# Attention stage: full-height score stacks with blanked spare rows, and a new placement of the Pool engine's normalise, bias and residual work over the steps

A Trainium2 kernel in raw Bass, reviewed for correctness before it was run.

## The reference

~~~python
import numpy as np
import jax
import jax.numpy as jnp
def _softmax(x, axis=-1):
    return jax.nn.softmax(x, axis=axis)
def _gelu(x):
    return jax.nn.gelu(x, approximate=True)
def _silu(x):
    return jax.nn.silu(x)
def _sigmoid(x):
    return jax.nn.sigmoid(x)
def _layernorm(x, axis=-1, eps=1e-05):
    m = jnp.mean(x, axis=axis, keepdims=True)
    v = jnp.var(x, axis=axis, keepdims=True)
    return (x - m) / jnp.sqrt(v + eps)
def _scatter_add(tgt, idx, src, axis=0):
    return tgt.at[idx].add(src)
def _segment_sum(src, seg, n):
    return jax.ops.segment_sum(src, seg, n)
kernel_name = 'mk_adaln_d1_jaxref_r4_3edea1'
def setup_inputs(seed: int=0):
    np.random.seed(seed)
    _w = jnp.asarray
    def _L0_attn_setup():
        import jax, jax.numpy as jnp
        import numpy as np
        N_HEAD = 16
        W_SCALE = 0.02
        key = jax.random.key(seed)
        ks = jax.random.split(key, 9)
        B, T, C = (4, 512, 256)
        x = jax.random.normal(ks[0], (B, T, C), dtype=jnp.float32)
        def w(k):
            return jax.random.normal(k, (C, C), dtype=jnp.float32) * W_SCALE
        return {'x': x, 'Wq': w(ks[1]), 'bq': jnp.zeros((C,), jnp.float32), 'Wk': w(ks[2]), 'bk': jnp.zeros((C,), jnp.float32), 'Wv': w(ks[3]), 'bv': jnp.zeros((C,), jnp.float32), 'Wp': w(ks[4]), 'bp': jnp.zeros((C,), jnp.float32)}
    _L0_attn_in = _L0_attn_setup()
    def _L0_ffn_setup():
        import jax, jax.numpy as jnp
        import numpy as np
        DIM = 256
        DEPTH = 2
        HEADS = 8
        DIM_HEAD = 64
        WINDOW = 128
        INNER = HEADS * DIM_HEAD
        HID = int(DIM * 4 * 2 / 3)
        B, N = (2, 2048)
        QK_SCALE = 8.0
        def shift_token(t):
            t1, t2 = jnp.split(t, 2, axis=-1)
            t2 = jnp.pad(t2, ((0, 0), (1, 0), (0, 0)))[:, :-1]
            return jnp.concatenate([t1, t2], axis=-1)
        def l2norm(t):
            return t / jnp.clip(jnp.linalg.norm(t, axis=-1, keepdims=True), 1e-12)
        def rotate_half(x):
            x1, x2 = jnp.split(x, 2, axis=-1)
            return jnp.concatenate([-x2, x1], axis=-1)
        def rotary_xpos(q, k):
            n = q.shape[-2]
            half_idx = jnp.arange(0, DIM_HEAD, 2, dtype=jnp.float32)
            inv_freq = 1.0 / 10000.0 ** (half_idx / DIM_HEAD)
            t = jnp.arange(n, dtype=jnp.float32)
            freqs = t[:, None] * inv_freq[None, :]
            freqs = jnp.concatenate([freqs, freqs], axis=-1)
            base = (half_idx + 0.4 * DIM_HEAD) / (1.4 * DIM_HEAD)
            power = (t - n // 2) / float(WINDOW // 2)
            scale = base[None, :] ** power[:, None]
            scale = jnp.concatenate([scale, scale], axis=-1)
            cos, sin = (jnp.cos(freqs), jnp.sin(freqs))
            q = q * cos * scale + rotate_half(q) * sin * scale
            k = k * cos / scale + rotate_half(k) * sin / scale
            return (q, k)
        def local_attention(q, k, v):
            b, h, n, d = q.shape
            w = n // WINDOW
            bq = q.reshape(b, h, w, WINDOW, d) * QK_SCALE
            bk = k.reshape(b, h, w, WINDOW, d)
            bv = v.reshape(b, h, w, WINDOW, d)
            def look_around(t):
                p = jnp.pad(t, ((0, 0), (0, 0), (1, 0), (0, 0), (0, 0)))
                return jnp.concatenate([p[:, :, :w], p[:, :, 1:]], axis=3)
            bk, bv = (look_around(bk), look_around(bv))
            bt = jnp.arange(n).reshape(w, WINDOW)
            btp = jnp.pad(bt, ((1, 0), (0, 0)), constant_values=-1)
            btk = jnp.concatenate([btp[:w], btp[1:]], axis=1)
            sim = jnp.einsum('bhwid,bhwjd->bhwij', bq, bk)
            i = bt[:, :, None]
            j = btk[:, None, :]
            mask = (i < j) | (i > j + WINDOW) | (j == -1)
            sim = jnp.where(mask, -jnp.finfo(sim.dtype).max, sim)
            attn = jax.nn.softmax(sim, axis=-1)
            out = jnp.einsum('bhwij,bhwjd->bhwid', attn, bv)
            return out.reshape(b, h, n, d)
        def _layer(x, wqkv, qs, ksc, wo, lg, lb, w1, b1, w2, b2):
            b, n, _ = x.shape
            h = shift_token(x)
            qkv = h @ wqkv
            q, k, v = jnp.split(qkv, 3, axis=-1)
            to_heads = lambda t: t.reshape(b, n, HEADS, DIM_HEAD).transpose(0, 2, 1, 3)
            q, k, v = (to_heads(q), to_heads(k), to_heads(v))
            q = l2norm(q) * qs
            k = l2norm(k) * ksc
            q, k = rotary_xpos(q, k)
            o = local_attention(q, k, v)
            o = o.transpose(0, 2, 1, 3).reshape(b, n, INNER)
            x = x + o @ wo
            h = shift_token(x)
            mu = h.mean(-1, keepdims=True)
            var = h.var(-1, keepdims=True)
            h = (h - mu) / jnp.sqrt(var + 1e-05) * lg + lb
            h = h @ w1 + b1
            a, g = jnp.split(h, 2, axis=-1)
            h = a * jax.nn.gelu(g, approximate=False)
            x = x + h @ w2 + b2
            return x
        key = jax.random.key(seed)
        ks = jax.random.split(key, 6)
        return {'x': jax.random.normal(ks[0], (B, N, DIM), jnp.float32), 'wqkv': jax.random.normal(ks[1], (DEPTH, DIM, 3 * INNER), jnp.float32) * 0.02, 'q_scale': jnp.ones((DEPTH, DIM_HEAD), jnp.float32), 'k_scale': jnp.ones((DEPTH, DIM_HEAD), jnp.float32), 'wo': jax.random.normal(ks[2], (DEPTH, INNER, DIM), jnp.float32) * 0.02, 'ln_g': jnp.ones((DEPTH, DIM), jnp.float32), 'ln_b': jnp.zeros((DEPTH, DIM), jnp.float32), 'w1': jax.random.normal(ks[3], (DEPTH, DIM, 2 * HID), jnp.float32) * 0.02, 'b1': jnp.zeros((DEPTH, 2 * HID), jnp.float32), 'w2': jax.random.normal(ks[4], (DEPTH, HID, DIM), jnp.float32) * 0.02, 'b2': jnp.zeros((DEPTH, DIM), jnp.float32)}
    _L0_ffn_in = _L0_ffn_setup()
    _L0_c = _w((lambda *s: np.random.randn(*s).astype(np.float32) * 0.05)(8, 256))
    _L0_wmod = _w((lambda *s: np.random.randn(*s).astype(np.float32) * 0.05)(256, 6 * 256) * 256 ** (-0.5))
    _d = {'L0_attn_x': _L0_attn_in['x'], 'L0_attn_Wq': _L0_attn_in['Wq'], 'L0_attn_bq': _L0_attn_in['bq'], 'L0_attn_Wk': _L0_attn_in['Wk'], 'L0_attn_bk': _L0_attn_in['bk'], 'L0_attn_Wv': _L0_attn_in['Wv'], 'L0_attn_bv': _L0_attn_in['bv'], 'L0_attn_Wp': _L0_attn_in['Wp'], 'L0_attn_bp': _L0_attn_in['bp'], 'L0_ffn_wqkv': _L0_ffn_in['wqkv'], 'L0_ffn_q_scale': _L0_ffn_in['q_scale'], 'L0_ffn_k_scale': _L0_ffn_in['k_scale'], 'L0_ffn_wo': _L0_ffn_in['wo'], 'L0_ffn_ln_g': _L0_ffn_in['ln_g'], 'L0_ffn_ln_b': _L0_ffn_in['ln_b'], 'L0_ffn_w1': _L0_ffn_in['w1'], 'L0_ffn_b1': _L0_ffn_in['b1'], 'L0_ffn_w2': _L0_ffn_in['w2'], 'L0_ffn_b2': _L0_ffn_in['b2'], 'L0_c': _L0_c, 'L0_wmod': _L0_wmod}
    _x0 = _d['L0_attn_x']
    _d['L0_attn_x'] = jax.random.normal(jax.random.fold_in(jax.random.key(seed), 1), (8, 1024, 256), dtype=_x0.dtype)
    del _x0
    return _d
def reference(L0_attn_x, L0_attn_Wq, L0_attn_bq, L0_attn_Wk, L0_attn_bk, L0_attn_Wv, L0_attn_bv, L0_attn_Wp, L0_attn_bp, L0_ffn_wqkv, L0_ffn_q_scale, L0_ffn_k_scale, L0_ffn_wo, L0_ffn_ln_g, L0_ffn_ln_b, L0_ffn_w1, L0_ffn_b1, L0_ffn_w2, L0_ffn_b2, L0_c, L0_wmod):
    def _L0_attn_ref(x, Wq, bq, Wk, bk, Wv, bv, Wp, bp):
        import jax, jax.numpy as jnp
        import numpy as np
        N_HEAD = 16
        W_SCALE = 0.02
        B, T, C = x.shape
        H = N_HEAD
        d = C // H
        def heads(W, b):
            return (jnp.einsum('btc,cd->btd', x, W) + b).reshape(B, T, H, d).transpose(0, 2, 1, 3)
        q = heads(Wq, bq)
        k = heads(Wk, bk)
        v = heads(Wv, bv)
        scale = 1.0 / jnp.sqrt(jnp.asarray(d, x.dtype))
        att = jnp.einsum('bhtd,bhsd->bhts', q, k) * scale
        causal = jnp.tril(jnp.ones((T, T), dtype=bool))
        att = jnp.where(causal[None, None, :, :], att, jnp.asarray(-jnp.inf, att.dtype))
        att = jax.nn.softmax(att, axis=-1)
        y = jnp.einsum('bhts,bhsd->bhtd', att, v)
        y = y.transpose(0, 2, 1, 3).reshape(B, T, C)
        y = jnp.einsum('btc,cd->btd', y, Wp) + bp
        return y
    def _L0_ffn_ref(x, wqkv, q_scale, k_scale, wo, ln_g, ln_b, w1, b1, w2, b2):
        import jax, jax.numpy as jnp
        import numpy as np
        DIM = 256
        DEPTH = 2
        HEADS = 8
        DIM_HEAD = 64
        WINDOW = 128
        INNER = HEADS * DIM_HEAD
        HID = int(DIM * 4 * 2 / 3)
        B, N = (2, 2048)
        QK_SCALE = 8.0
        def shift_token(t):
            t1, t2 = jnp.split(t, 2, axis=-1)
            t2 = jnp.pad(t2, ((0, 0), (1, 0), (0, 0)))[:, :-1]
            return jnp.concatenate([t1, t2], axis=-1)
        def l2norm(t):
            return t / jnp.clip(jnp.linalg.norm(t, axis=-1, keepdims=True), 1e-12)
        def rotate_half(x):
            x1, x2 = jnp.split(x, 2, axis=-1)
            return jnp.concatenate([-x2, x1], axis=-1)
        def rotary_xpos(q, k):
            n = q.shape[-2]
            half_idx = jnp.arange(0, DIM_HEAD, 2, dtype=jnp.float32)
            inv_freq = 1.0 / 10000.0 ** (half_idx / DIM_HEAD)
            t = jnp.arange(n, dtype=jnp.float32)
            freqs = t[:, None] * inv_freq[None, :]
            freqs = jnp.concatenate([freqs, freqs], axis=-1)
            base = (half_idx + 0.4 * DIM_HEAD) / (1.4 * DIM_HEAD)
            power = (t - n // 2) / float(WINDOW // 2)
            scale = base[None, :] ** power[:, None]
            scale = jnp.concatenate([scale, scale], axis=-1)
            cos, sin = (jnp.cos(freqs), jnp.sin(freqs))
            q = q * cos * scale + rotate_half(q) * sin * scale
            k = k * cos / scale + rotate_half(k) * sin / scale
            return (q, k)
        def local_attention(q, k, v):
            b, h, n, d = q.shape
            w = n // WINDOW
            bq = q.reshape(b, h, w, WINDOW, d) * QK_SCALE
            bk = k.reshape(b, h, w, WINDOW, d)
            bv = v.reshape(b, h, w, WINDOW, d)
            def look_around(t):
                p = jnp.pad(t, ((0, 0), (0, 0), (1, 0), (0, 0), (0, 0)))
                return jnp.concatenate([p[:, :, :w], p[:, :, 1:]], axis=3)
            bk, bv = (look_around(bk), look_around(bv))
            bt = jnp.arange(n).reshape(w, WINDOW)
            btp = jnp.pad(bt, ((1, 0), (0, 0)), constant_values=-1)
            btk = jnp.concatenate([btp[:w], btp[1:]], axis=1)
            sim = jnp.einsum('bhwid,bhwjd->bhwij', bq, bk)
            i = bt[:, :, None]
            j = btk[:, None, :]
            mask = (i < j) | (i > j + WINDOW) | (j == -1)
            sim = jnp.where(mask, -jnp.finfo(sim.dtype).max, sim)
            attn = jax.nn.softmax(sim, axis=-1)
            out = jnp.einsum('bhwij,bhwjd->bhwid', attn, bv)
            return out.reshape(b, h, n, d)
        def _layer(x, wqkv, qs, ksc, wo, lg, lb, w1, b1, w2, b2):
            b, n, _ = x.shape
            h = shift_token(x)
            qkv = h @ wqkv
            q, k, v = jnp.split(qkv, 3, axis=-1)
            to_heads = lambda t: t.reshape(b, n, HEADS, DIM_HEAD).transpose(0, 2, 1, 3)
            q, k, v = (to_heads(q), to_heads(k), to_heads(v))
            q = l2norm(q) * qs
            k = l2norm(k) * ksc
            q, k = rotary_xpos(q, k)
            o = local_attention(q, k, v)
            o = o.transpose(0, 2, 1, 3).reshape(b, n, INNER)
            x = x + o @ wo
            h = shift_token(x)
            mu = h.mean(-1, keepdims=True)
            var = h.var(-1, keepdims=True)
            h = (h - mu) / jnp.sqrt(var + 1e-05) * lg + lb
            h = h @ w1 + b1
            a, g = jnp.split(h, 2, axis=-1)
            h = a * jax.nn.gelu(g, approximate=False)
            x = x + h @ w2 + b2
            return x
        for l in range(DEPTH):
            x = _layer(x, wqkv[l], q_scale[l], k_scale[l], wo[l], ln_g[l], ln_b[l], w1[l], b1[l], w2[l], b2[l])
        return x
    x = L0_attn_x
    mod = (_silu(L0_c) @ L0_wmod).reshape(L0_c.shape[0], 6, 1, -1)
    sa, ca, ga, sb, cb, gb = (mod[:, 0], mod[:, 1], mod[:, 2], mod[:, 3], mod[:, 4], mod[:, 5])
    ga = (2 * (ga >= 0) - 1) * jnp.maximum(jnp.abs(ga), 0.25)
    gb = (2 * (gb >= 0) - 1) * jnp.maximum(jnp.abs(gb), 0.25)
    h = _layernorm(x, axis=-1) * (1 + ca) + sa
    x = x + ga * _L0_attn_ref(h, L0_attn_Wq, L0_attn_bq, L0_attn_Wk, L0_attn_bk, L0_attn_Wv, L0_attn_bv, L0_attn_Wp, L0_attn_bp)
    h = _layernorm(x, axis=-1) * (1 + cb) + sb
    x = x + gb * _L0_ffn_ref(h, L0_ffn_wqkv, L0_ffn_q_scale, L0_ffn_k_scale, L0_ffn_wo, L0_ffn_ln_g, L0_ffn_ln_b, L0_ffn_w1, L0_ffn_b1, L0_ffn_w2, L0_ffn_b2)
    return x
_drawn_inputs = setup_inputs
def setup_inputs(seed=0):
    import zlib
    import numpy as np
    out = dict(_drawn_inputs(seed))
    spreads = {'L0_attn_bq': (0.0, 0.8),
     'L0_attn_bk': (0.0, 2.0),
     'L0_attn_bv': (0.0, 0.8),
     'L0_attn_bp': (0.0, 0.317),
     'L0_ffn_q_scale': (1.0, 0.6),
     'L0_ffn_k_scale': (1.0, 0.6),
     'L0_ffn_ln_g': (1.0, 0.6),
     'L0_ffn_ln_b': (0.0, 0.8),
     'L0_ffn_b1': (0.0, 0.8),
     'L0_ffn_b2': (0.0, 0.746)}
    factors = {'L0_attn_Wq': 8.0,
     'L0_attn_Wk': 8.0,
     'L0_attn_Wv': 8.0,
     'L0_attn_Wp': 6.661,
     'L0_ffn_wqkv': 6.849,
     'L0_ffn_wo': 6.74,
     'L0_ffn_w1': 4.769,
     'L0_ffn_w2': 4.75}
    for name, (base, spread) in spreads.items():
        noise = np.random.default_rng([zlib.crc32(name.encode()), seed]).standard_normal(out[name].shape)
        drawn = base * np.exp(spread * noise) if base else spread * noise
        out[name] = jnp.asarray(drawn.astype(out[name].dtype))
    for name, factor in factors.items():
        out[name] = (out[name] * factor).astype(out[name].dtype)
    return out
~~~

## The kernel before

This version passed the check below.

Parts that the change does not touch are left out, as marked.

~~~python
from contextlib import ExitStack
import numpy as np
import concourse.bass as bass
from concourse import mybir
F32 = mybir.dt.float32
F32R = mybir.dt.float32r
BF16 = mybir.dt.bfloat16
I32 = mybir.dt.int32
ALU = mybir.AluOpType
ACT = mybir.ActivationFunctionType
AX = mybir.AxisListType
P = 128
B, T, C = 8, 1024, 256
TB = T // P
CK = C // P
NMOD = 6
LN_EPS = 1e-5
MASKED = -1e30
H1, D1 = 16, C // 16
G1 = H1 // 4
TERMS_Q = (0, 0, 1)
TERMS_K = (0, 1, 0)
KROWS = len(TERMS_Q) * D1
MROWS = KROWS + 2
VW = 32
NENG = 5
def clear(nc, sems):
    with nc.Block() as block:
        @block.sync
        def _(sp):
            for s in sems[0::NENG]:
                sp.sem_clear(s)
        @block.gpsimd
        def _(pool):
            for s in sems[1::NENG]:
                pool.sem_clear(s)
        @block.scalar
        def _(act):
            for s in sems[2::NENG]:
# ... lines 40 to 76 left out
class Signal:
    def __init__(self, sems, nc, name, per, by=1):
        self.sem, self.per, self.by, self.seen = sems.enter_context(nc.semaphore(name)), per, by, 0
        sems.signals.append(self)
    def at(self, i, n):
        return i * (self.per * self.by) + ((self.per + n) * self.by + 1)
    def before(self, i, n):
        return self.at(i, n - self.per)
class Chain(Signal):
# ... lines 86 to 101 left out
def modulation_stage(nc, sems, c_in, wmod, mod_dram):
    with ExitStack() as ctx:
        sb = lambda name, shape, dt=F32: ctx.enter_context(nc.sbuf_tensor(name, shape, dt))
        ps = lambda name, shape, dt=F32: ctx.enter_context(nc.psum_tensor(name, shape, dt))
# ... lines 106 to 116 left out
        loaded = sems.enter_context(nc.semaphore("m_loaded"))
        w_loaded = sems.enter_context(nc.semaphore("m_w_loaded"))
        ident_made = sems.enter_context(nc.semaphore("m_ident_made"))
        exp_done = sems.enter_context(nc.semaphore("m_exp_done"))
        turned = sems.enter_context(nc.semaphore("m_turned"))
        silu_done = sems.enter_context(nc.semaphore("m_silu_done"))
        silu_t_done = sems.enter_context(nc.semaphore("m_silu_t_done"))
        product = sems.enter_context(nc.semaphore("m_product"))
        rows_done = sems.enter_context(nc.semaphore("m_rows_done"))
        stored = sems.enter_context(nc.semaphore("m_stored"))
# ... lines 127 to 161 left out
        def _(dve):
            steps.start(dve, 0)
            dve.wait_ge(exp_done, 1)
            steps.step(dve.tensor_scalar(grown[:, :], grown[:, :], 1.0, None, ALU.add))
            steps.step(dve.reciprocal(grown[:, :], grown[:, :]))
            dve.tensor_tensor(silu[:, :], cond[:, :], grown[:, :], ALU.mult).then_inc(silu_done, 1)
# ... lines 168 to 172 left out
            scales, gates = mod[:, 1:5:3, :], mod[:, 2:6:3, :]
            steps.step(dve.tensor_scalar(scales, scales, 1.0, None, ALU.add))
            steps.step(dve.scalar_tensor_tensor(out=size[:, :, :], in0=gates, scalar=-1.0, in1=gates,
                                                op0=ALU.mult, op1=ALU.max))
            steps.step(dve.tensor_scalar(size[:, :, :], size[:, :, :], 0.25, None, ALU.max))
            steps.step(dve.tensor_scalar(sign[:, :, :], gates, 0.0, 2.0, ALU.is_ge, ALU.mult))
            steps.step(dve.tensor_scalar(sign[:, :, :], sign[:, :, :], 1.0, None, ALU.subtract))
            steps.step(dve.tensor_tensor(gates, size[:, :, :], sign[:, :, :], ALU.mult))
            steps.end()
            dve.tensor_copy(cond[:, 0:1], mod[:, 0, 0:1]).then_inc(rows_done, 1)
def score_steps():
    return [(half, s) for half in range(2) for s in range(4 * half + 4)]
STEPS1 = score_steps()
NSTEP = len(STEPS1)
LAST = G1 - 1
DIAGONALS = [n for n, (half, s) in enumerate(STEPS1) if s >= 4 * half]
NDIAGONAL = len(DIAGONALS)
SCALE_PIECES = 16
SCALED = 12
PIECES_AT = (0, 1, 1, 1, 2, 2, 2, 2, 1, 1, 1, 2)
BIAS_AT = ((2, 8), (2, 9), (2, 10), (2, 11))
ROWS_AT = ((0, 6), (0, 8))
assert sum(PIECES_AT) == SCALE_PIECES and len(PIECES_AT) == NSTEP
UNIT_AT = ((5, 1), (3, 0), (2, 0), (0, 0), (5, 0), (4, 0), (1, 0), (4, 1), (7, 1), (7, 0), (6, 1), (6, 0))
UNITS = [(t, piece, pair) for t, piece in UNIT_AT for pair in range(2)]
assert sorted(UNIT_AT) == [(t, piece) for t in range(TB) for piece in range(t // 4 + 1)]
NUNIT = len(UNITS)
PER_STEP = NUNIT // NSTEP
UNIT_LEAD = 4
def units_at(g, n):
    k = PER_STEP * (n + UNIT_LEAD)
    group, k = (g + 1, k) if k < NUNIT else (g + 2, k - NUNIT)
    return [(group % G1, k + j, group // G1) for j in range(PER_STEP)]
PREP_AT = {(1, 0): [("xT", 0), ("xT", 1)]}
for _n, (_m, _half) in enumerate((m, half) for m in (0, CK, 1, CK + 1) for half in range(2)):
    PREP_AT[1, 1 + _n] = [("qk", _m, _half)]
for _q, _at in enumerate(((3, 7), (3, 9), (3, 10), (0, 0))):
    PREP_AT[_at] = [("v", _q)]
MATRICES = (0, CK, 1, CK + 1)
AFTER_AT = {(0, 3): [("yT", 0), ("yT", 1)]}
# ... lines 213 to 216 left out
def step_fills(g, n, ahead, mode):
    units = [(("u", group, k), ahead + later) for group, k, later in units_at(g, n) if mode != "closing" or later == 0]
    fills = [(("s", g, n, 0), ahead)] + units[:1] + [(("s", g, n, 1), ahead)] + units[1:]
    if mode == "body":
        fills += [(what, ahead if g == 0 else 1) for what in PREP_AT.get((g, n), [])]
        fills += [(what, 0) for what in AFTER_AT.get((g, n), [])]
    return fills
def fill_orders():
    in_order = lambda table: [what for at in sorted(table, key=lambda at: ((at[0] - 1) % G1, at[1])) for what in table[at]]
    later_groups = [(g, n) for g in range(1, G1) for n in range(NSTEP)]
    body = [x for g, n in later_groups for x in step_fills(g, n, 0, "body")]
    body += [x for n in range(NSTEP) for x in step_fills(0, n, 1, "body")]
    lead = [(what, 0) for what in in_order(PREP_AT)] + [(("u", 0, k), 0) for k in range(NUNIT)]
    lead += [(("u", 1, k), 0) for k in range(PER_STEP * UNIT_LEAD)]
    lead += [x for n in range(NSTEP) for x in step_fills(0, n, 0, "lead")]
    closing = [x for g, n in later_groups for x in step_fills(g, n, 0, "closing")]
    closing += [(what, 0) for what in in_order(AFTER_AT)]
    return {"lead": lead, "body": body, "closing": closing}
NSLOT = 3
ORDERS = fill_orders()
SLOT_OF = {what: n % NSLOT for n, (what, _) in enumerate(ORDERS["body"])}
def fill_counts():
    groups_first = lambda what: (what[1], what[2:]) if what[0] in "su" else (0, ())
    seen, counts = {}, {}
    for what, _ in sorted(ORDERS["body"], key=lambda x: groups_first(x[0]) if x[0][0] in "su" else (0, ())):
        key = stream_of(what), SLOT_OF[what]
        counts[what] = seen.get(key, 0)
        seen[key] = counts[what] + 1
    return counts, seen
COUNT_OF, FILLS_OF = fill_counts()
def fills_before():
    before = {}
    for mode, order in ORDERS.items():
        last = {} if mode == "lead" else {SLOT_OF[what]: (what, at - 1) for what, at in ORDERS["body"]}
        for what, at in order:
            before[mode, what] = last.get(SLOT_OF[what])
            last[SLOT_OF[what]] = (what, at)
    return before
FILL_BEFORE = fills_before()
def attention_stage(nc, sems, x_in, w_in, b_in, mod_dram, x1_dram, f_dram, parts_unused, max_unused, turns):
    with ExitStack() as ctx:
        sb = lambda name, shape, dt=F32: ctx.enter_context(nc.sbuf_tensor(name, shape, dt))
        ps = lambda name, shape, dt=F32: ctx.enter_context(nc.psum_tensor(name, shape, dt))
        sig = lambda name, per, by=1: Signal(sems, nc, name, per, by)
        plain = lambda name: sems.enter_context(nc.semaphore(name))
        NW = 4
        NT = len(TERMS_Q)
        parts_dram = [nc.dram_tensor(f"a_parts_{n}", (2, C, T), F32, kind="Internal").ap() for n in "qk"]
        w_hi = sb("a_w_hi", [P, CK, NW, C], F32R)
        w_lo = sb("a_w_lo", [P, CK, NW, C], F32R)
        b_qk = sb("a_b_qk", [P, 2, CK])
        b_v = sb("a_b_v", [P, 1, C])
        b_p = sb("a_b_p", [P, C])
        gate_bp = sb("a_gate_bp", [P, 1, C])
        ident = sb("a_ident", [P, P])
        ident_h = sb("a_ident_h", [P, 2, P], BF16)
        mask_ts = sb("a_mask_ts", [P, 2, P], BF16)
        mod_in = sb("a_mod_in", [P, 2, C])
        modb = sb("a_modb", [P, NMOD - 3, C])
        xl = sb("a_xl", [P, TB, C])
        x1 = sb("a_x1", [P, TB, C])
        f_t = sb("a_f_t", [P, TB, C])
        y = sb("a_y", [P, TB, C])
        norms = {}
        for name in ("x", "f"):
            norms[name] = dict(stats=sb(f"a_{name}_stats", [P, TB, 6]), aggr=sb(f"a_{name}_aggr", [P, TB, 2]),
                               rstd=sb(f"a_{name}_rstd", [P, TB]), var=sb(f"a_{name}_var", [P, TB]),
                               log=sb(f"a_{name}_log", [P, TB]), tmp=sb(f"a_{name}_tmp", [P, TB]))
        h_hi = sb("a_h_hi", [P, CK, T], F32R)
        h_lo = sb("a_h_lo", [P, CK, T], F32R)
        qk_p = sb("a_qk_p", [P, 2, 2, T], F32R)
        q_st = sb("a_q_st", [P, H1 // 2, T], F32R)
        k_st = sb("a_k_st", [P, H1 // 2, T], F32R)
        v_t = sb("a_v_t", [P, TB, H1, VW])
# ... lines 291 to 307 left out
        END = 6
# ... lines 309 to 327 left out
        NMAX = 4
# ... lines 329 to 349 left out
        NORM_STEPS = 4
# ... lines 351 to 375 left out
        def _(sp):
            sp.dma_start(xl[:, :, :], rows_of(x_in, 0)).then_inc(x_loaded.sem, 16)
            sp.dma_start(mod_in[:, :, :].rearrange("p r c -> p (r c)"), mod_rows(0, 0, 2)).then_inc(mod_in_loaded.sem, 16)
            for n in range(NW):
                sp.dma_start(w_raw[:, :, n, :], w_in[n].rearrange("(k p) n -> p k n", p=P)).then_inc(w_loaded, 16)
            with nc.allow_non_contiguous_dma(reason="the biases of q and k go one to a partition"):
                for n in range(2):
                    sp.dma_start(b_qk[:, n, :], b_in[n].rearrange("(m p) -> p m", p=P)).then_inc(w_loaded, 16)
# ... lines 384 to 396 left out
            def load_stacks(g, a):
                for n in range(2):
                    sp.wait_ge(parts_stored[n].sem, parts_stored[n].at(a, 1 + g // (G1 // CK)))
                for st, terms, w in ((q_st, TERMS_Q, 0), (k_st, TERMS_K, 1)):
                    for j, part in enumerate(terms):
                        rows = parts_dram[w][part, 4 * g * D1:(4 * g + 4) * D1, :]\
                            .rearrange("(p r d) t -> r d p t", r=2, d=D1)
                        for r in range(2):
                            to = st[64 * r + j * D1:64 * r + (j + 1) * D1, 2 * g:2 * g + 2, :]
                            sp.dma_start(to.bitcast(F32), rows[r]).then_inc(stacks_loaded[g].sem, 16)
            def scores_are_met(g, i):
                sp.wait_ge(values_met.sem, values_met.at(i, g * NSTEP))
                sp.sem_inc(stacks_free.sem, 1)
            def pass_maxima(g, a):
                sp.wait_ge(max_taken.sem, max_taken.at(a, g + 1))
                for r in range(2):
                    for j in range(2):
                        sp.dma_start(q_st[64 * r + KROWS + j:64 * r + KROWS + j + 1, 2 * g:2 * g + 2, :]
                                     .rearrange("j p (b t) -> j (p b) t", t=P).bitcast(F32),
                                     m_part[2 * TB * r:2 * TB * (r + 1), j, :].bitcast(F32))\
                          .then_inc(max_loaded[g].sem, 16)
            def load_rows(a):
                sp.wait_ge(f_stored.sem, f_stored.at(a, 0))
                sp.dma_start(modb[:, :, :].rearrange("p r c -> p (r c)"), mod_rows(a, 2, NMOD - 1))\
                  .then_inc(mod_loaded.sem, 16)
                sp.wait_ge(x1_stored.sem, x1_stored.at(a, 0))
                sp.dma_start(x1[:, :, :], rows_of(x_in, a)).then_inc(xr_loaded.sem, 16)
            def store_x1(a):
                sp.wait_ge(x1_done.sem, x1_done.at(a, 2))
                sp.dma_start(rows_of(x1_dram, a), x1[:, :, :]).then_inc(x1_stored.sem, 16)
            def begin_next(a):
                load_x(a + 2, (a + 2) % turns)
                store_parts(0, a + 1)
                store_parts(1, a + 1)
                load_stacks(0, a + 1)
            def later_groups(a, last=False):
# ... lines 433 to 437 left out
                scores_are_met(3, a)
                load_stacks(2, a + 1)
                pass_maxima(0, a + 1)
                scores_are_met(4, a)
                load_stacks(3, a + 1)
                pass_maxima(1, a + 1)
                store_x1(a)
                if not last:
                    begin_next(a + 1)
                pass_maxima(2, a + 1)
                sp.wait_ge(f_done.sem, f_done.at(a, 1))
                sp.dma_start(rows_of(f_dram, a), f_t[:, :, :]).then_inc(f_stored.sem, 16)
                load_rows(a + 1)
            store_parts(0, 0)
            store_parts(1, 0)
            load_stacks(0, 0)
            load_x(1, 1)
            store_parts(2, 0)
            store_parts(3, 0)
            for g in range(1, G1):
                load_stacks(g, 0)
            pass_maxima(0, 0)
            load_rows(0)
            pass_maxima(1, 0)
            begin_next(0)
            pass_maxima(2, 0)
            for i in range(turns - 2):
                later_groups(i)
            later_groups(turns - 2, last=True)
            pass_maxima(3, turns - 1)
            store_x1(turns - 1)
            sp.wait_ge(end_done, 2)
            sp.dma_start(rows_of(f_dram, turns - 1), f_t[:, :, :]).then_inc(f_stored.sem, 16)
            sp.wait_ge(f_stored.sem, f_stored.at(turns, 0))
            sp.wait_ge(x1_stored.sem, x1_stored.at(turns, 0))
# ... lines 473 to 475 left out
        def _(pool):
# ... lines 477 to 480 left out
            pool.wait_ge(const_made, 4)
            pool.memset(v_t[:, :, :, D1:D1 + 1], 1.0).then_inc(const_made, 1)
            pool.memset(mx[:, :, :, :, :, :], MASKED).then_inc(const_made, 1)
            for r in range(2):
                pool.wait_ge(const_made, 6 + r)
                pool.memset(k_st[64 * r + 32:64 * r + 64, :, :].bitcast(F32), -1.0).then_inc(const_made, 1)
            pool.wait_ge(const_made, 8)
            pool.affine_select(out=ident[:, :], in_=ident[:, :], compare_op=ALU.not_equal, fill=1.0, base=0,
                               pattern=[[-1, P]], channel_multiplier=1).then_inc(const_made, 1)
            for r in range(2):
                rows = slice(64 * r, 64 * r + 64)
                for m, op, fill in ((ident_h, ALU.not_equal, 1.0), (mask_ts, ALU.is_ge, MASKED)):
                    pool.wait_ge(const_made, 9 + 2 * r + (0 if m is ident_h else 1))
                    pool.affine_select(out=m[rows, :, :], in_=m[rows, :, :], compare_op=op, fill=fill, base=0,
                                       pattern=[[64, 2], [-1, P]], channel_multiplier=1).then_inc(const_made, 1)
            pool.wait_ge(w_loaded, 16 * (NW + 4))
            def modulate(dst, src, name, shift, scale, scaled, done, k, a):
                aggr, rstd = norms[name]["aggr"], norms[name]["rstd"]
                ts = slice(2 * (k % 4), 2 * (k % 4) + 2)
                if k < TB:
                    pool.wait_ge(rstd_of[name].sem, rstd_of[name].at(a, 1))
                    pool.tensor_scalar(dst[:, k, :], src[:, k, :], aggr[:, k, 0:1], rstd[:, k:k + 1],
                                       ALU.subtract, ALU.mult).then_inc(scaled.sem, 1)
                elif k < SCALED:
                    pool.wait_ge(scaled.sem, scaled.at(a, TB))
                    pool.tensor_tensor(dst[:, ts, :], dst[:, ts, :], scale.broadcast_to([P, 2, C]), ALU.mult)\
                        .then_inc(scaled.sem, 1)
                else:
                    pool.wait_ge(scaled.sem, scaled.at(a, SCALED))
                    ins = pool.tensor_tensor(dst[:, ts, :], dst[:, ts, :], shift.broadcast_to([P, 2, C]), ALU.add)
                    if k == SCALE_PIECES - 1:
                        ins.then_inc(done.sem, 1)
            def modulate_x(k, a):
# ... lines 514 to 516 left out
            def modulate_f(k, a):
                modulate(f_t, x1, "f", modb[:, 1:2, :], modb[:, 2:3, :], f_scaled, f_done, k, a)
            def clear_future(g, n, a):
                for pair in range(2):
                    _, _, back, k = slot_of(("s", g, n, pair))
                    pool.wait_ge(back.sem, back.at(a, k + 1))
                    block = e_t[:, (g * NSTEP + n) % 2, 2 * pair:2 * pair + 2, 0:P]
                    pool.affine_select(out=block, in_=block, compare_op=ALU.is_ge, fill=0.0, base=0,
                                       pattern=[[0, 2], [1, P]], channel_multiplier=-1).then_inc(cleared.sem, 1)
            def add_bias(q, i):
                if q == 0:
                    pool_steps.start(pool, i)
                    pool.wait_ge(mod_loaded.sem, mod_loaded.at(i, 1))
                    pool.wait_ge(xr_loaded.sem, xr_loaded.at(i, 1))
                    pool_steps.step(pool.tensor_tensor(gate_bp[:, 0, :], modb[:, 0, :], b_p[:, :], ALU.mult))
                    pool_steps.end()
                ts = slice(2 * q, 2 * q + 2)
                ins = pool.tensor_tensor(x1[:, ts, :], x1[:, ts, :], gate_bp[:, :, :].broadcast_to([P, 2, C]), ALU.add)
                if q == 3:
                    ins.then_inc(biased.sem, 1)
            def add_rows(p, i):
                pool.wait_ge(biased.sem, biased.at(i, 1))
                pool.wait_ge(gated.sem, gated.at(i, 2 * p + 2))
                for q in range(2):
                    ts = slice(4 * p + 2 * q, 4 * p + 2 * q + 2)
                    ins = pool.tensor_tensor(x1[:, ts, :], x1[:, ts, :], f_t[:, ts, :], ALU.add)
                ins.then_inc(x1_done.sem, 1)
            def program(mode, i):
                if mode == "lead":
                    for k in range(SCALE_PIECES):
                        modulate_x(k, 1)
                for g, a in groups(mode, i):
                    for n in range(NSTEP):
                        if n in DIAGONALS:
                            clear_future(g, n, a)
                        before = sum(PIECES_AT[:n])
                        for k in range(before, before + PIECES_AT[n]):
                            if g == 1 and i > 0:
                                modulate_f(k, i - 1)
                            if g == 3 and mode == "body":
                                modulate_x(k, i + 2)
                        if (g, n) in BIAS_AT:
                            add_bias(BIAS_AT.index((g, n)), i)
                        if mode == "body" and (g, n) in ROWS_AT:
                            add_rows(ROWS_AT.index((g, n)), i)
                if mode == "closing":
                    add_rows(0, i)
                    rows, shape = f_t[:, END:TB, :], [P, TB - END, C]
                    pool.wait_ge(end_scaled, 1)
                    pool.tensor_tensor(rows, rows, modb[:, 2:3, :].broadcast_to(shape), ALU.mult)\
                        .then_inc(end_scaled, 1)
                    pool.wait_ge(end_scaled, 2)
                    pool.tensor_tensor(rows, rows, modb[:, 1:2, :].broadcast_to(shape), ALU.add).then_inc(end_done, 1)
            pool.sem_inc(x_scaled.sem, SCALED)
            run(pool, program)
        def inverse_root(act, chain, name, a):
            n = norms[name]
            act.wait_ge(var_of[name].sem, var_of[name].at(a, 1))
            chain.step(act.activation(n["log"][:, :], n["var"][:, :], ACT.Ln))
            act.activation(n["rstd"][:, :], n["log"][:, :], ACT.Exp, scale=-0.5).then_inc(seeded_of[name].sem, 1)
        @block.scalar
        def _(act):
# ... lines 579 to 584 left out
            def program(mode, i):
                chain = act_lead_steps if mode == "lead" else act_steps
                chain.start(act, 0 if mode == "lead" else i)
                def high(what, done, a):
                    slot, filled, _, k = slot_of(what)
                    act.wait_ge(filled.sem, filled.at(a, k + 1))
                    act.activation(h_hi[:, what[1], :], slot[:, :], ACT.Copy).then_inc(done.sem, 1)
                def qk_high(what, a):
                    _, m, half = what
                    j = MATRICES.index(m)
                    slot, filled, _, k = slot_of(what)
                    act.wait_ge(filled.sem, filled.at(a, k + 1))
# ... lines 597 to 614 left out
                def copy_output(g, half, a):
                    act.wait_ge(values_met.sem, values_met.at(a, g * NSTEP + (NSTEP if half else 4)))
                    act.wait_ge(out_turned.sem, out_turned.at(a, 2 * g + half))
                    act.activation(o_un[:, :], outp[:, :], ACT.Copy).then_inc(out_read.sem, 1)
                def maxima_high(g, a):
                    act.wait_ge(max_turned.sem, max_turned.at(a, g + 1))
                    for other in range(G1):
                        loaded = max_loaded[other]
                        act.wait_ge(loaded.sem, loaded.at(a, NMAX if other < g else 0))
                    act.activation(m_part[:, 0, :], misc[0:4 * TB, 0:P], ACT.Copy).then_inc(max_hi.sem, 1)
                if mode == "lead":
# ... lines 626 to 665 left out
        def _(pe):
            pe.wait_ge(const_made, 13)
            pe.wait_ge(lo_split, 1)
            def program(mode, i):
# ... lines 670 to 697 left out
                def project_qk(what, a):
# ... lines 699 to 702 left out
                    slot, filled = fill(what, a)
                    w, col = m // CK, slice((m % CK) * P, (m % CK + 1) * P)
                    tok = slice(512 * half, 512 * half + 512)
                    for c in range(CK):
                        mm = three(slot[:, 0:512], (w_hi[:, c, w, col], w_lo[:, c, w, col]),
# ... lines 708 to 728 left out
                def add_mask(slot, at, mask, spans):
                    for part, (lo, hi) in enumerate(spans):
                        for r in range(2):
                            rows = slice(64 * r, 64 * r + 64)
                            mm = pe.matmul(slot[:, 512 * r + at + lo:512 * r + at + hi], ident_h[rows, part, :],
                                           mask[rows, part, lo:hi], start=False, stop=(part == 1))
                    return mm
                def first_pass(g, k, a):
                    t, piece, pair = UNITS[k]
                    if k == 0:
                        pe.wait_ge(stacks_loaded[g].sem, stacks_loaded[g].at(a, 4 * NT))
                    slot, filled = fill(("u", g, k), a)
                    cols = min(512, (t + 1) * P - 512 * piece)
                    diagonal = piece == t // 4
                    for r in range(2):
                        rows = slice(64 * r, 64 * r + KROWS)
                        mm = pe.matmul(slot[:, 512 * r:512 * r + cols], q_st[rows, 2 * g + pair, t * P:(t + 1) * P],
                                       k_st[rows, 2 * g + pair, 512 * piece:512 * piece + cols],
                                       start=True, stop=not diagonal)
                    if diagonal:
                        mm = add_mask(slot, cols - P, mask_ts, ((0, P), (64, P)))
                    mm.then_inc(filled.sem, 1)
                def turn_maxima(g, a):
                    pe.wait_ge(nm_done.sem, nm_done.at(a, g + 1))
                    if mode != "lead" or g:
                        taken_g, taken_a = ((g - 1) % G1, a - (g == 0))
                        pe.wait_ge(out_taken.sem, out_taken.at(taken_a, 2 * taken_g + 1))
                    pe.transpose(misc[0:4 * TB, 0:P], nm[:, :, :, :].rearrange("p r q t -> p (r q t)"), ident[:, :])\
                      .then_inc(max_turned.sem, 1)
                def scores(g, n, pair, a):
                    half, s = STEPS1[n]
# ... lines 760 to 762 left out
                    for r in range(2):
                        rows = slice(64 * r, 64 * r + MROWS)
                        mm = pe.matmul(slot[:, 512 * r:512 * r + cols], k_st[rows, 2 * g + pair, s * P:(s + 1) * P],
                                       q_st[rows, 2 * g + pair, lo:lo + cols], start=True, stop=True)
                    mm.then_inc(filled.sem, 1)
                def meet_values(g, n, a):
# ... lines 769 to 772 left out
                    if n in DIAGONALS:
                        pe.wait_ge(cleared.sem, cleared.at(a, 2 * (g * NDIAGONAL + DIAGONALS.index(n)) + 2))
                    if g == 0 and s % 2 == 0 and s >= 4 * half:
                        read_of(("v", s // 2), a)
                    if s == 0:
                        pe.wait_ge(out_read.sem, out_read.at(a, 2 * g + half))
                    for h in range(4):
                        mm = pe.matmul(outp[32 * h:32 * h + VW, lo:512], v_t[:, s, 4 * g + h, :],
                                       e_t[:, (g * NSTEP + n) % 2, h, 0:512 - lo],
                                       start=(s == 0), stop=(s == 4 * half + 3))
                    mm.then_inc(values_met.sem, 1)
# ... lines 784 to 834 left out
        def _(dve):
            def program(mode, i):
                chain = lead_steps if mode == "lead" else dve_steps
                chain.start(dve, 0 if mode == "lead" else i)
                step = chain.step
                def statistics(name, src, ts):
                    for t in ts:
                        ins = dve.bn_stats(norms[name]["stats"][:, t, :], src[:, t, :])
# ... lines 843 to 851 left out
                def nearer(name, a):
                    n = norms[name]
                    dve.wait_ge(seeded_of[name].sem, seeded_of[name].at(a, 1))
                    newton_rsqrt(dve, chain, n["rstd"][:, :], n["var"][:, :], n["tmp"][:, :])\
                        .then_inc(rstd_of[name].sem, 1)
                def normalise(dst, src, name, ts):
                    n = norms[name]
                    for t in ts:
# ... lines 860 to 881 left out
                def take_values(what, a):
                    slot, filled, back, k = slot_of(what)
                    dve.wait_ge(filled.sem, filled.at(a, k + 1))
                    dve.tensor_tensor(v_t[:, 2 * what[1]:2 * what[1] + 2, :, 0:D1],
                                      slot[:, 0:2 * C].rearrange("p (t h d) -> p t h d", t=2, d=D1),
                                      b_v[:, :, :].rearrange("p o (h d) -> p o h d", d=D1)
                                      .broadcast_to([P, 2, H1, D1]), ALU.add).then_inc(back.sem, 1)
                def reduce_unit(g, k, a):
                    t, piece, pair = UNITS[k]
# ... lines 891 to 927 left out
                def x1_statistics(p, a):
                    dve.wait_ge(x1_done.sem, x1_done.at(a, p + 1))
                    return statistics("f", x1, range(4 * p, 4 * p + 4))
                def finish(what, a):
# ... lines 932 to 939 left out
                if mode == "lead":
# ... lines 941 to 950 left out
                    dve.tensor_tensor(xl[:, :, :], xl[:, :, :], mod_in[:, 0:1, :].broadcast_to([P, TB, C]),
                                      ALU.add).then_inc(h_ready.sem, 1)
                    for c in range(CK):
                        low(("xT", c), xT_hi, 0)
# ... lines 955 to 1014 left out
                if mode == "closing":
                    divide_output(LAST, 1, i)
                    for at in sorted(AFTER_AT):
                        for what in AFTER_AT[at]:
                            finish(what, i)
                    dve.wait_ge(gated.sem, gated.at(i, 4))
                    dve.wait_ge(biased.sem, biased.at(i, 1))
                    dve.tensor_tensor(x1[:, 4:TB, :], x1[:, 4:TB, :], f_t[:, 4:TB, :], ALU.add)\
                        .then_inc(x1_done.sem, 1)
                    dve.wait_ge(x1_done.sem, x1_done.at(i, 2))
                    step(statistics("f", x1, range(TB)))
                    variances("f")
                    nearer("f", i)
                    dve.wait_ge(rstd_of["f"].sem, rstd_of["f"].at(i, 1))
                    normalise(f_t, x1, "f", range(END, TB)).then_inc(end_scaled, 1)
                    step(normalise(f_t, x1, "f", range(END)))
                    step(dve.tensor_tensor(f_t[:, 0:END, :], f_t[:, 0:END, :],
                                           modb[:, 2:3, :].broadcast_to([P, END, C]), ALU.mult))
                    dve.tensor_tensor(f_t[:, 0:END, :], f_t[:, 0:END, :], modb[:, 1:2, :].broadcast_to([P, END, C]),
                                      ALU.add).then_inc(end_done, 1)
                if mode == "body":
                    chain.end()
            run(dve, program)
H2, D2, WIN = 8, 64, 128
NWIN = T // WIN
PAIRS = H2 // 2
NPP = NWIN * PAIRS
INNER = H2 * D2
HID = C * 4 * 2 // 3
HK = -(-HID // P)
HPAD = HK * P
HLAST = HID - (HK - 1) * P
QK_SCALE = 8.0
NORM_MIN = 1e-12
UNIT = 2
UT = UNIT * WIN
NU = NWIN // UNIT
K_RING = 3
HALVES = 2
SPW = 2
SPS = SPW * NWIN
PPS = 2
FIRST = -4
TURN_AT, MEET_AT, OUT_AT = 1, 2, 3
PROJECT_AT, ROTATE_AT = -3, -2
PIECES = ("qk0", "qk1", "v", "wo", "w100", "w101", "w110", "w111", "w2a", "w2b", "w2c")
# ... lines 1061 to 1145 left out
def layers_stage(nc, sems, pre, f_in, f_out, tables, weights, mod_dram, x1_dram, turns):
    with ExitStack() as ctx:
        sb = lambda name, shape, dt=F32: ctx.enter_context(nc.sbuf_tensor(f"{pre}_{name}", shape, dt))
        ps = lambda name, shape, dt=F32: ctx.enter_context(nc.psum_tensor(f"{pre}_{name}", shape, dt))
        plain = lambda name: sems.enter_context(nc.semaphore(f"{pre}_{name}"))
# ... lines 1151 to 1153 left out
        FILL_AT = plan_fills(frame)
# ... lines 1155 to 1291 left out
        NNORM, NBIAS, NTAB = 2, 4 + 1, 4 + 2
# ... lines 1293 to 1298 left out
        def weights_split(eng, name, w):
            eng.wait_ge(lo_split, w // (turns * NWIN) * len(order) + order.index(name) + 1)
        @block.sync
        def _(sp):
# ... lines 1303 to 1394 left out
            for u in range(NU):
                sp.wait_ge(f_stored[u], 16 * turns * len(weights))
        @block.gpsimd
        def _(pool):
# ... lines 1399 to 1458 left out
            def finish(u):
# ... lines 1460 to 1463 left out
                rows = fr[:, blocks_of(u), :]
                pool.tensor_tensor(rows, rows, gate_r[:, :, :].broadcast_to([P, UNIT, C]), ALU.mult).then_inc(gated, 1)
                pool.wait_ge(gated, n + 1)
                pool.tensor_tensor(rows, rows, x1_l[:, :, :], ALU.add).then_inc(finished, 1)
            for g in frame.range:
                if frame.half(g) is not None:
# ... lines 1470 to 1807 left out
        def _(dve):
# ... lines 1809 to 1839 left out
            def nearer_norms(w):
# ... lines 1841 to 1844 left out
                dve.scalar_tensor_tensor(out=inv[:, t, :], in0=inv_tmp[:, :], scalar=1.5, in1=inv[:, t, :],
                                         op0=ALU.add, op1=ALU.mult).then_inc(inv_done, 1)
            def row_tops(h):
                w = h // SPW
# ... lines 1849 to 1881 left out
            def add_attention(w):
                src, back = filled(dve, ("wo", w))
                t = w % NWIN
                reached(dve, f_stored[t // UNIT], w // NWIN, 16)
                dve.tensor_tensor(fr[:, t, :], src[:, 0:C], fl[:, t, :], ALU.add).then_inc(back, 1)
            def first_moments(u):
                w = UNIT * (u % NU)
# ... lines 1889 to 1894 left out
            def moments(u):
# ... lines 1896 to 1903 left out
                step(ins)
                dve.tensor_scalar(var[:, :], aggr[:, :, 1], LN_EPS, None, ALU.add).then_inc(var_done, 1)
            def norm(u):
                w = UNIT * (u % NU)
# ... lines 1908 to 1922 left out
            def gated_products(u, w, rows):
                dve.wait_ge(bias_loaded, 16 * NBIAS * (u // layer_units + 1))
                for m in range(HK):
                    src, back = filled(dve, ("ag", u, m))
                    dve.wait_ge(gelu_done, HK * u + m + 1)
                    dve.scalar_tensor_tensor(out=ag[:, m, 0, :], in0=src[:, 0:UT], scalar=b1_c[:, 0, m:m + 1],
                                             in1=ag[:, m, 1, :], op0=ALU.add, op1=ALU.mult).then_inc(back, 1)
                    if m == HK // 2 - 1 and w is not None:
                        query_lo(w)
                    if HK // 2 <= m < HK // 2 + CK and rows:
                        rows_lo(*rows, m - HK // 2)
            def add_unit(u):
                src, back = filled(dve, ("w2", u))
                dve.wait_ge(b2_added, u + 1)
                rows = fr[:, blocks_of(u), :].rearrange("p t c -> p (t c)")
                dve.tensor_tensor(rows, src[:, :], rows, ALU.add).then_inc(back, 1)
            for g in frame.range:
                u = frame.unit(g, ADD_AT)
# ... lines 1941 to 1996 left out
FIRST_LAYERS = []
# ... lines 1998 to 2007 left out
_INS = (["L0_attn_x", "L0_c", "L0_wmod"] + ["L0_attn_W" + n for n in "qkvp"] + ["L0_attn_b" + n for n in "qkvp"]
        + ["L0_ffn_" + n for n in ("wqkv", "q_scale", "k_scale", "wo", "ln_g", "ln_b", "w1", "b1", "w2", "b2")])
DEPTH = 2
# ... lines 2011 to 2015 left out
def build(nc, ins, tables, out, turns=B):
    scratch = lambda name, shape, dt=F32: nc.dram_tensor(name, shape, dt, kind="Internal").ap()
# ... lines 2018 to 2032 left out
def kernel(**inputs):
# ... lines 2034 to 2037 left out
    for name in _INS:
        arrays[f"in_{name}"] = np.ascontiguousarray(inputs[name])
        ins[name] = nc.dram_tensor(f"in_{name}", arrays[f"in_{name}"].shape, F32, kind="ExternalInput").ap()
    arrays["rotary_tables"] = rotary_tables()
    tables = nc.dram_tensor("rotary_tables", (4, T, D2), F32, kind="ExternalInput").ap()
    out = nc.dram_tensor("out_0", (B, T, C), F32, kind="ExternalOutput").ap()
# ... lines 2044 to 2047 left out
~~~

## The change

The score matmuls now contract over whole 64-row halves. The two rows of the running maxima move to the end of each half, and the spare rows of `q_st` are zeroed once, so that the -1 rows of `k_st` add nothing there. Pool's elementwise pieces are placed by separate tables for the feed-forward norm, the next input's norm, the bias and the residual rows. Most of that work moves into the steps without a diagonal block, so that `clear_future` is held up less.

~~~diff
--- before.py
+++ after.py
@@ -20,9 +20,10 @@
 G1 = H1 // 4
 TERMS_Q = (0, 0, 1)
 TERMS_K = (0, 1, 0)
 KROWS = len(TERMS_Q) * D1
-MROWS = KROWS + 2
+MROWS = 64
+UROWS = MROWS - 2
 VW = 32
 NENG = 5
 def clear(nc, sems):
     with nc.Block() as block:
@@ -188,12 +189,17 @@
 DIAGONALS = [n for n, (half, s) in enumerate(STEPS1) if s >= 4 * half]
 NDIAGONAL = len(DIAGONALS)
 SCALE_PIECES = 16
 SCALED = 12
-PIECES_AT = (0, 1, 1, 1, 2, 2, 2, 2, 1, 1, 1, 2)
-BIAS_AT = ((2, 8), (2, 9), (2, 10), (2, 11))
-ROWS_AT = ((0, 6), (0, 8))
-assert sum(PIECES_AT) == SCALE_PIECES and len(PIECES_AT) == NSTEP
+F_AT = {(1, n): k for n, k in enumerate((1, 1, 1, 1, 3, 3, 3, 3))}
+X_AT = {(3, 4): 3, (3, 5): 3, (3, 6): 3, (3, 7): 2, (0, 2): 1, (0, 4): 2, (0, 5): 2}
+BIAS_AT = {(2, 5): (0,), (2, 6): (1,), (2, 7): (2, 3)}
+ROWS_AT = {(0, 6): (0, 1), (0, 8): (2,), (0, 9): (3,)}
+assert sum(F_AT.values()) == sum(X_AT.values()) == SCALE_PIECES
+def pieces_at(plan, at):
+    place = lambda at: ((at[0] - 1) % G1, at[1])
+    before = sum(k for other, k in plan.items() if place(other) < place(at))
+    return range(before, before + plan.get(at, 0))
 UNIT_AT = ((5, 1), (3, 0), (2, 0), (0, 0), (5, 0), (4, 0), (1, 0), (4, 1), (7, 1), (7, 0), (6, 1), (6, 0))
 UNITS = [(t, piece, pair) for t, piece in UNIT_AT for pair in range(2)]
 assert sorted(UNIT_AT) == [(t, piece) for t in range(TB) for piece in range(t // 4 + 1)]
 NUNIT = len(UNITS)
@@ -268,8 +274,9 @@
         b_v = sb("a_b_v", [P, 1, C])
         b_p = sb("a_b_p", [P, C])
         gate_bp = sb("a_gate_bp", [P, 1, C])
         ident = sb("a_ident", [P, P])
+        q_blank = plain("a_q_blank")
         ident_h = sb("a_ident_h", [P, 2, P], BF16)
         mask_ts = sb("a_mask_ts", [P, 2, P], BF16)
         mod_in = sb("a_mod_in", [P, 2, C])
         modb = sb("a_modb", [P, NMOD - 3, C])
@@ -410,9 +417,9 @@
             def pass_maxima(g, a):
                 sp.wait_ge(max_taken.sem, max_taken.at(a, g + 1))
                 for r in range(2):
                     for j in range(2):
-                        sp.dma_start(q_st[64 * r + KROWS + j:64 * r + KROWS + j + 1, 2 * g:2 * g + 2, :]
+                        sp.dma_start(q_st[64 * r + UROWS + j:64 * r + UROWS + j + 1, 2 * g:2 * g + 2, :]
                                      .rearrange("j p (b t) -> j (p b) t", t=P).bitcast(F32),
                                      m_part[2 * TB * r:2 * TB * (r + 1), j, :].bitcast(F32))\
                           .then_inc(max_loaded[g].sem, 16)
             def load_rows(a):
@@ -449,8 +456,9 @@
                 sp.dma_start(rows_of(f_dram, a), f_t[:, :, :]).then_inc(f_stored.sem, 16)
                 load_rows(a + 1)
             store_parts(0, 0)
             store_parts(1, 0)
+            sp.wait_ge(q_blank, 2)
             load_stacks(0, 0)
             load_x(1, 1)
             store_parts(2, 0)
             store_parts(3, 0)
@@ -492,8 +500,12 @@
                 for m, op, fill in ((ident_h, ALU.not_equal, 1.0), (mask_ts, ALU.is_ge, MASKED)):
                     pool.wait_ge(const_made, 9 + 2 * r + (0 if m is ident_h else 1))
                     pool.affine_select(out=m[rows, :, :], in_=m[rows, :, :], compare_op=op, fill=fill, base=0,
                                        pattern=[[64, 2], [-1, P]], channel_multiplier=1).then_inc(const_made, 1)
+            pool.wait_ge(const_made, 13)
+            pool.memset(q_st[32:64, :, :].bitcast(F32), 0.0).then_inc(q_blank, 1)
+            pool.wait_ge(q_blank, 1)
+            pool.memset(q_st[96:128, :, :].bitcast(F32), 0.0).then_inc(q_blank, 1)
             pool.wait_ge(w_loaded, 16 * (NW + 4))
             def modulate(dst, src, name, shift, scale, scaled, done, k, a):
                 aggr, rstd = norms[name]["aggr"], norms[name]["rstd"]
                 ts = slice(2 * (k % 4), 2 * (k % 4) + 2)
@@ -533,35 +545,37 @@
                 ts = slice(2 * q, 2 * q + 2)
                 ins = pool.tensor_tensor(x1[:, ts, :], x1[:, ts, :], gate_bp[:, :, :].broadcast_to([P, 2, C]), ALU.add)
                 if q == 3:
                     ins.then_inc(biased.sem, 1)
-            def add_rows(p, i):
+            def add_rows(q, i):
                 pool.wait_ge(biased.sem, biased.at(i, 1))
-                pool.wait_ge(gated.sem, gated.at(i, 2 * p + 2))
-                for q in range(2):
-                    ts = slice(4 * p + 2 * q, 4 * p + 2 * q + 2)
-                    ins = pool.tensor_tensor(x1[:, ts, :], x1[:, ts, :], f_t[:, ts, :], ALU.add)
-                ins.then_inc(x1_done.sem, 1)
+                pool.wait_ge(gated.sem, gated.at(i, 2 * (q // 2) + 2))
+                ts = slice(2 * q, 2 * q + 2)
+                ins = pool.tensor_tensor(x1[:, ts, :], x1[:, ts, :], f_t[:, ts, :], ALU.add)
+                if q % 2:
+                    ins.then_inc(x1_done.sem, 1)
             def program(mode, i):
                 if mode == "lead":
                     for k in range(SCALE_PIECES):
                         modulate_x(k, 1)
                 for g, a in groups(mode, i):
                     for n in range(NSTEP):
                         if n in DIAGONALS:
                             clear_future(g, n, a)
-                        before = sum(PIECES_AT[:n])
-                        for k in range(before, before + PIECES_AT[n]):
-                            if g == 1 and i > 0:
+                        if i > 0:
+                            for k in pieces_at(F_AT, (g, n)):
                                 modulate_f(k, i - 1)
-                            if g == 3 and mode == "body":
+                        if mode != "lead":
+                            for q in BIAS_AT.get((g, n), ()):
+                                add_bias(q, i)
+                        if mode == "body":
+                            for k in pieces_at(X_AT, (g, n)):
                                 modulate_x(k, i + 2)
-                        if (g, n) in BIAS_AT:
-                            add_bias(BIAS_AT.index((g, n)), i)
-                        if mode == "body" and (g, n) in ROWS_AT:
-                            add_rows(ROWS_AT.index((g, n)), i)
+                            for q in ROWS_AT.get((g, n), ()):
+                                add_rows(q, i)
                 if mode == "closing":
-                    add_rows(0, i)
+                    for q in range(2):
+                        add_rows(q, i)
                     rows, shape = f_t[:, END:TB, :], [P, TB - END, C]
                     pool.wait_ge(end_scaled, 1)
                     pool.tensor_tensor(rows, rows, modb[:, 2:3, :].broadcast_to(shape), ALU.mult)\
                         .then_inc(end_scaled, 1)
@@ -740,9 +754,9 @@
                     slot, filled = fill(("u", g, k), a)
                     cols = min(512, (t + 1) * P - 512 * piece)
                     diagonal = piece == t // 4
                     for r in range(2):
-                        rows = slice(64 * r, 64 * r + KROWS)
+                        rows = slice(64 * r, 64 * r + UROWS)
                         mm = pe.matmul(slot[:, 512 * r:512 * r + cols], q_st[rows, 2 * g + pair, t * P:(t + 1) * P],
                                        k_st[rows, 2 * g + pair, 512 * piece:512 * piece + cols],
                                        start=True, stop=not diagonal)
                     if diagonal:
~~~

## The check

The check is the build for the chip, then a run in the instruction-level simulator with its race detector on. The run must end, and the outputs must be finite and agree with the reference within bounds. The ways it can end:

A. it passes
B. a data race: two accesses to the same memory (SBUF, PSUM or DRAM) that nothing orders, a PSUM bank conflict among them
C. a semaphore race: a wait that different increments can meet, or an increment or clear that is not ordered with a wait and can change what the wait sees
D. deadlock or hang: instructions wait on each other for ever, whether the build finds the cycle, the simulator stops, or the run times out
E. NaN or inf turns up in an output or on the way
F. wrong values: finite, but they differ from the reference by more than the check allows
G. a read of memory that was never written or still holds another tile's data, or an access out of bounds
H. the build refuses the kernel: no space, an operand or instruction that the hardware rules do not allow, or a check of the builder such as low-precision accumulation
I. the chip stops the program with an error

## The review, before the run

**Stack rows.**
- `KROWS` is 48, `MROWS` 64, `UROWS` 62. `load_stacks` writes rows 0–47 of each half.
- `k_st` rows 32–63 are set to -1.0 before any load, so rows 48–63 stay -1.
- `q_st[32:64]` and `q_st[96:128]` are zeroed over all eight pair columns. Rows 48–61 are therefore 0 and rows 62–63 hold the two maxima parts.
- The first pass reads rows 0–61 and adds 14 products of 0 and -1. The scores read rows 0–63 and subtract both parts. The values are unchanged and no row is read unwritten.
- The memsets start at partitions 32 and 96 and reuse the `bitcast(F32)` form already used on `k_st`.

**Order of the blanking.**
- The memset covers rows 32–47, which the third term's DMA also writes. `sp.wait_ge(q_blank, 2)` stands before the first `load_stacks`, and every later stack or maxima DMA follows on SP.
- The two Pool increments are serialised by `pool.wait_ge(q_blank, 1)`, so 2 means both are done.
- PE reaches the zeros through `stacks_loaded[g]`, whose DMAs were issued after SP's wait.
- `const_made` reaches 13: 4, two memsets (6), two `k_st` memsets (8), `ident` (9), four selects (13). Pool does the blanking before its `w_loaded` wait, so SP cannot stall for ever.
- `pass_maxima` writes rows 62–63 only, disjoint from `first_pass`. The stack-reuse waits are unchanged.

**Piece counts.**
- `F_AT` is 4·1 + 4·3 = 16. `X_AT` is 3+3+3+2+1+2+2 = 16.
- `pieces_at` orders groups 1, 2, 3, 0, which is the body's order. X pieces 0–10 fall at (3,4)–(3,7) and 11–15 at (0,2)–(0,5).
- The calls use `i + 2`, not `a`, so crossing into group 0 keeps the right turn. The `scaled` waits at 8 and 12 follow their own increments.

**Input norm ending later.** `h_ready` for turn i+2 now rises at (0,5). Its use is the `xT` preparation at (1,0) of the next body. The next `load_x` on SP follows `store_x1`, which waits for the residual at (0,9).

**Bias earlier.**
- (2,5) waits for `mod_loaded` and `xr_loaded`. SP reaches `load_rows(i)` after `pass_maxima(2, i)` and `f_done`, which Pool now gives at (1,7).
- None of that needs Pool past (2,5). For turn 0 the load is issued in the lead.
- `x1` is reloaded only after `x1_stored` and `f_done`.

**Residual rows.**
- q = 0, 1 wait for `gated` 2, and q = 2, 3 for `gated` 4. `x1_done` rises on odd q, still twice a turn.
- The increment at q = 3 covers q = 2 by Pool's order, as the old pair and the last-only `biased` increment already relied on.
- Closing runs q = 0, 1 for one increment and DVE gives the second.

**Least trust: cross-engine progress.**
- `x1_done` now completes at (0,9), one step later. Pool first waits for `rstd_of["f"]` at (1,0), one step earlier.
- Before the (1,0) wait Pool has already issued `clear_future(1,0)`. With two `e_t` halves, ACT can run into step (1,2) and PE can meet (1,0). DVE's `nearer("f")` must come no later than about there. The old table waited at (1,1), which suggests the root is ready near (1,0).
- For (0,9), DVE must reduce the units of step 8 before it waits in `x1_statistics(1)`. With three slots the second score fill of step 9 reuses the slot of step 8's last unit. A wait placed at the head of step 8 would deadlock; a later place is more natural. Those lines are not shown.

**Smaller doubts.** A hidden alias of `q_st`, for instance `w_raw`, would race with the new memset. `f_t`, `x1` or `h_hi` fit that shape better. `if i > 0` is now evaluated in the lead too and needs an integer there. One extra semaphore and no extra SBUF are used.

A 0.80, B 0.05, C 0.01, D 0.08, E 0.01, F 0.02, G 0.01, H 0.02, I 0.00

Forecast: A

## The result

The version passed the check. It also gave the right result on a Trainium2 chip.

## Which parts matter

Each of these was run through the same check:

- the change without its part at lines 414 to 414 (from `sp.dma_start(q_st[64 * r + KROWS + j:64 * r + KROWS + j + 1, 2 * g:2 *`) of the kernel before: passed the check
- the change without its part at lines 453 to 496 (from `load_stacks(0, 0)`) of the kernel before: read memory that it had not written, or went out of bounds ("RuntimeError: Attempt to read data for sbuf tensor a_q_st (id: 45) accessed memory that's partially uninitialized")
- the change without its part at lines 537 to 543 (from `def add_rows(p, i):`) of the kernel before: was refused by the build ("IndexError: slice (Some(8), Some(10), None) for dimension 1 is out of range [0, 8] for [128, 8, 256] /   line 585, in _: run(pool, program) /   line 371, in run: program("body", i)")

## Why

**Spare rows.** Each 64-row half of `q_st` takes 48 rows from `load_stacks`, and `UROWS = MROWS - 2` makes `first_pass` read rows 0–61. In the code shown, the 14 rows 48–61 have one writer after the change: `pool.memset(q_st[32:64, :, :].bitcast(F32), 0.0)` and its twin at 96. Against the -1 rows of `k_st` they add zero.

The run without the blanking and its wait decides this place. It stopped with "Attempt to read data for sbuf tensor a_q_st (id: 45) accessed memory that's partially uninitialized". The message names no instruction. In code order the first reader is `first_pass`, since a group's scores need its maxima.

**Blanking against the loads.** The memset also covers rows 32–47, which the third term's DMA fills. `sp.wait_ge(q_blank, 2)` stands on SP before `load_stacks(0, 0)`, and every later write to `q_st` in the code shown is issued on SP after it. The second memset waits for the first, so the value 2 means both have landed. PE sees the zeros through `stacks_loaded[g]`, whose DMAs follow that wait. A wait for 1 would leave the upper half free to race with the load; that slip was not run, nor was the wait alone left out.

**Place of the maxima.** With `UROWS + j` the maxima lie in rows 62–63, outside `first_pass`. The run with `KROWS + j` kept also passed. The arithmetic suggests why. Rows 48–49 are zero in the first turn, and in later turns they hold the previous turn's maxima when `first_pass` reads them. Since `k_st` is -1 in every key column there, this shifts all scores of one query by one amount. The new maxima carry the same shift, and the scores end with a per-query offset.

A softmax does not change under such an offset while the exponentials stay in range, and the ones column of `v_t` sums the same exponentials. So this move keeps the subtracted number a true maximum. The check does not need it for these inputs. How far the offset may drift for other inputs was not run, and the division lies in lines left out.

**Pool's pieces.** `F_AT` gives 4 + 12 = 16 and `X_AT` 11 + 5 = 16. `pieces_at` orders groups as 1, 2, 3, 0, so the x pieces run on from (3, 7) to (0, 2). Each `scaled` wait on Pool follows Pool's own increments. Sorting group 0 first would call pieces 5–15 of a turn before its pieces 0–4, so piece 8 would wait on `scaled` for increments that Pool issues later; this was not run.

**Residual rows.** `add_rows(q, i)` covers two blocks a call, and `if q % 2:` keeps `x1_done` at two increments a turn, as `x1_done.at(a, 2)` expects. The run with the old function failed in the build: the new call with 2 gave `4 * p` = 8, the slice (8, 10) of a dimension of 8. That shows the calls and the function must change together; it says nothing of the new placement.

**Progress between engines.** Pool now waits for `rstd_of["f"]` at (1, 0), and the second `x1_done` comes at (0, 9). The full version ended, so no wait closed a cycle in that run. Much of the programs of DVE, ACT and PE is left out, and no run moved one table alone. The evidence does not settle how much room these placements have, or whether they save time.

## On a chip

The version also gave the right result on a Trainium2 chip, as the result states, so the pass is not only the simulator's. By the Trainium skill's GPSIMD Engine Reference the Q7 cores are not held together between Pool instructions; each serves its own partitions in order, so `x1_done` on the odd call of `add_rows` should cover the even call too; the page does not state this conclusion itself. Whether every relative timing of the engines gives the same result is shown by nothing above.

## The review in hindsight

The forecast was right. The deciding step was to give each row of a half a writer and then to follow the new zeros to the readers: "SP cannot stall for ever", and "PE reaches the zeros through `stacks_loaded[g]`, whose DMAs were issued after SP's wait". The run without the blanking confirms that the writer was needed.

One point was right but not pursued. The review listed "`pass_maxima` writes rows 62–63 only, disjoint from `first_pass`" among the safe places and did not ask what an overlap would do. The run with the old rows passed. Multiplying the old maxima by the -1 rows of `k_st` shows an offset common to all keys of a query, which the softmax removes while the exponentials stay in range. The check did not catch the old form of this line on these inputs, and the code shown was enough to suspect that.

The doubt about cross-engine progress rested on lines left out and was sized with care: 0.08 for D. The piece counts, 16 and 16, and the two `x1_done` increments a turn were worked out correctly.

## What to carry to other kernels

When a matmul is widened over rows that used to be skipped, name the writer of every added row in both operands, and the wait that puts that write before the first load and the first read; without the writer the run above stopped on a partly uninitialised tensor. When a helper's index changes its meaning, check every call against the tensor's size and keep the increments per turn. A pass may also hide a line the check cannot see: a constant added to all scores of one query leaves a softmax unchanged while the exponentials stay in range.
